# A change to a kernel

A Trainium2 kernel in raw Bass. Each change is traced through the code before it is run; then its result is given, and at the end why.

## The inputs

The reference program's inputs, by name, type and shape:

~~~text
x: float32 [8, 128, 512]
ctx_4096: float32 [8, 128, 512]
mask_BxSxS2_bk0: bool [8, 128, 128]
g_xattn: float32 [1]
g_ffn: float32 [1]
L0_xattn_position_bias: float32 [32, 128, 128]
L0_xattn_ln_weight: float32 [512]
L0_xattn_w_q: float32 [4096, 512]
L0_xattn_w_k: float32 [4096, 512]
L0_xattn_w_v: float32 [4096, 512]
L0_xattn_w_out: float32 [512, 4096]
L0_ffn_W_base: float32 [512, 512]
L0_ffn_b_base: float32 [512]
L0_ffn_W_gate: float32 [8, 512]
L0_ffn_A: float32 [8, 16, 512]
L0_ffn_B: float32 [8, 512, 16]
~~~

## The kernel

This version passes the check below. Parts that the changes do not touch are left out, as marked.

~~~python
from contextlib import ExitStack
import concourse.bass as bass
from concourse import mybir
ALU = mybir.AluOpType
ACT = mybir.ActivationFunctionType
F32 = mybir.dt.float32
F32R = mybir.dt.float32r
U8 = mybir.dt.uint8
U32 = mybir.dt.uint32
AX_X = mybir.AxisListType.X
P = 128
B = 8
D = 512
C = D // P
H = 32
T = B * P
HALF = B // 2
E = 8
R = 16
ER = E * R
AG = ER + E
EPS = 1e-5
MASKED = -1e30
BANK = 512
WARM_UP = 9
GROUPS = 12
V_GROUPS = 4
X_FIRST = 8
STEPS = 7
PLACES = 4
PER_GROUP = STEPS * PLACES
S_P1, S_P2, S_P5, S_P6, S_P7, S_P4, S_P3 = range(STEPS)
A11, A12, A21, A22 = range(4)
B11, B12, B21, B22 = range(4)
LO_BY_POOL = (S_P1, S_P2, S_P4)
DVE_RING = 6
ACT_RING = 2
TURNS = (2, 2, 4, 4, 4, 4, 4, 4, 2, 2)
TURN_OF = [n for n, size in enumerate(TURNS) for _ in range(size)]
FIRST_OF = [sum(TURNS[:n]) for n in range(len(TURNS))]
LAST_TURN = len(TURNS) - 1
LAST = H - 1
MOST = max(TURNS)
def prod(g, i, t):
    if g == GROUPS - 1:
        return PER_GROUP * g + PER_GROUP // 2 * (t // 2) + 2 * i + t % 2 + 1
    return PER_GROUP * g + PLACES * i + t + 1
def parts(g):
    return ((0, 1), (2, 3)) if g == GROUPS - 1 else (tuple(range(PLACES)),)
def dve_block(g, kind, t):
    if g == GROUPS - 1:
        return 12 * g + 6 * (t // 2) + 2 * kind + t % 2
    return 12 * g + PLACES * kind + t
def placed(g, t):
    return PLACES * g + t + 1
def program(nc, x, ctx, mask, gates, bias, ln_w, w_v, w_k, w_q, w_o, w_base, b_base, w_ag, w_b, out):
    with ExitStack() as stack:
        def sem(name):
            return stack.enter_context(nc.semaphore(name))
        def pb(name):
            return stack.enter_context(nc.psum_tensor(name, [P, BANK], F32))
        k_scr = nc.dram_tensor("k_scr", (H, P, T), F32).ap()
        q_scr = nc.dram_tensor("q_scr", (H, P, T), F32).ap()
        v_scr = nc.dram_tensor("v_scr", (H // 4, P, B, 4 * P), F32).ap()
        def sb(name, shape, dt=F32):
            return stack.enter_context(nc.sbuf_tensor(name, shape, dt))
        ident = sb("ident", [P, P])
        ln_w_sb = sb("ln_w_sb", [P, C])
        gates_sb, gates_tanh = sb("gates_sb", [P, 2]), sb("gates_tanh", [P, 2])
        stats, moments = sb("stats", [P, B, 6]), sb("moments", [P, B, 2])
        var_eps, rstd, rms_in, rms_inv, x_scale = (
            sb(n, [P, B]) for n in ("var_eps", "rstd", "rms_in", "rms_inv", "x_scale"))
        x_factor, x_shift = sb("x_factor", [P, B]), sb("x_shift", [P, B])
        y_shift = sb("y_shift", [P, B])
        half_neg, minus_one = sb("half_neg", [P, B]), sb("minus_one", [P, 1])
        experts = sb("experts", [P, E])
        row_any, row_scale = sb("row_any", [P, B]), sb("row_scale", [P, B])
        neg_max, sums, sums_inv, prob_scale = (
            sb(n, [P, 2, B]) for n in ("neg_max", "sums", "sums_inv", "prob_scale"))
        logits, top8, top_i = sb("logits", [P, 2, E]), sb("top8", [P, 2, 8]), sb("top_i", [P, 2, 8], U32)
        top_f = sb("top_f", [P, 2, 2])
        gap, ratio, ratio1, w_first, w_second = (
            sb(n, [P, 2]) for n in ("gap", "ratio", "ratio1", "w_first", "w_second"))
        route1, route2, route = (sb(n, [P, 2, E]) for n in ("route1", "route2", "route"))
        hw = sb("hw", [P, 2, ER])
        hwT_hi, hwT_lo = sb("hwT_hi", [P, 2, P], F32R), sb("hwT_lo", [P, 2, P], F32R)
        wo_raw = sb("wo_raw", [P, 2, D])
        with ExitStack() as first:
            def s1(name, shape, dt=F32):
                return first.enter_context(nc.sbuf_tensor(name, shape, dt))
            w_hi = [s1(f"w_hi{i}", [P, 2 * BANK], F32R) for i in range(STEPS)]
            w_lo = [s1(f"w_lo{i}", [P, 2 * BANK], F32R) for i in range(STEPS)]
            t_hi = [s1(f"t_hi{i}", [P, 2, BANK], F32R) for i in range(STEPS)]
            t_lo = [s1(f"t_lo{i}", [P, 2, BANK], F32R) for i in range(STEPS)]
            w_raw = [s1(f"w_raw{i}", [P, 2 * BANK]) for i in range(4)]
            w_sum = s1("w_sum", [P, 2 * BANK])
            t_raw = [s1(f"t_raw{i}", [P, 2, BANK]) for i in range(4)]
            t_sum = [s1(f"t_sum{i}", [P, 2, BANK]) for i in range(2)]
            x_ring = [s1(f"x_ring{i}", [P, D]) for i in range(3)]
            kept_p1 = [s1(f"kept_p1_{t}", [P, BANK]) for t in range(PLACES)]
            kept_u2 = [s1(f"kept_u2_{t}", [P, BANK]) for t in range(PLACES)]
            dve_out = [s1(f"dve_out{i}", [P, BANK]) for i in range(DVE_RING)]
            act_out = [s1(f"act_out{i}", [P, BANK]) for i in range(ACT_RING)]
        with ExitStack() as second:
            def s2(name, shape, dt=F32):
                return second.enter_context(nc.sbuf_tensor(name, shape, dt))
            probsT = [s2(f"probsT{p}", [P, B, P]) for p in range(2)]
            attn_hi = [[s2(f"attn_hi{p}_{j}", [P, T], F32R) for j in range(MOST)] for p in range(2)]
            attn_lo = [[s2(f"attn_lo{p}_{j}", [P, T], F32R) for j in range(MOST)] for p in range(2)]
            wo_hi = [[s2(f"wo_hi{p}_{j}", [P, D], F32R) for j in range(MOST)] for p in range(2)]
            wo_lo = [[s2(f"wo_lo{p}_{j}", [P, D], F32R) for j in range(MOST)] for p in range(2)]
            wbase_lo = s2("wbase_lo", [P, C, D], F32R)
            kT = [s2(f"kT{p}", [P, T]) for p in range(2)]
            qT = [s2(f"qT{p}", [P, T]) for p in range(2)]
            pos_bias = [s2(f"pos_bias{p}", [P, P]) for p in range(2)]
            b_base_sb = s2("b_base_sb", [P, D])
            s2("room0", [P, P * 2])
            v = [s2(f"v{p}", [P, B, P]) for p in range(3)]
            mask_bias = s2("mask_bias", [P, B, P])
            probs = [s2(f"probs{p}", [P, B, P]) for p in range(2)]
            full_bias = s2("full_bias", [P, B, P])
            mask8 = s2("mask8", [P, B, P], U8)
            s2("room1", [P, P * 2])
            acc = s2("acc", [P, B, D])
            wbase_hi = s2("wbase_hi", [P, C, D], F32R)
            ag = s2("ag", [P, C, AG])
            wb_hi, wb_lo = s2("wb_hi", [P, D], F32R), s2("wb_lo", [P, D], F32R)
        with ExitStack() as third:
            def s3(name, shape, dt=F32):
                return third.enter_context(nc.sbuf_tensor(name, shape, dt))
            s3("room2", [P, 2 * B * P])
            yT_hi = s3("yT_hi", [P, C, T], F32R)
            yT_lo_at = [attn_lo[0][c] for c in range(C)]
        y_norm = [buf[:, i * D:(i + 1) * D] for buf in kT + qT for i in range(2)]
        y_whole = [v[i][:, 0:C, :].rearrange("p c n -> p (c n)") for i in range(2)]
        chain = [pb(f"chain{t}") for t in range(PLACES)]
        extra = [pb(f"extra{t}") for t in range(PLACES)]
        score, attended, turned, out_bank = chain[0:2], chain[2:4], extra[0:2], extra[2:4]
        ident_made, consts_made, small_loaded, tanh_made = (
            sem(n) for n in ("ident_made", "consts_made", "small_loaded", "tanh_made"))
        w_loaded = [sem(f"w_loaded{i}") for i in range(4)]
        t_loaded = [sem(f"t_loaded{i}") for i in range(4)]
        first_w_loaded = [sem(f"first_w_loaded{c}") for c in range(2)]
        first_t_loaded = [sem(f"first_t_loaded{c}") for c in range(2)]
        first_w_hi, first_w_lo, first_t_hi, first_t_lo = (
            sem(n) for n in ("first_w_hi", "first_w_lo", "first_t_hi", "first_t_lo"))
        w_hi_made = [sem(f"w_hi_made{i}") for i in range(STEPS)]
        w_lo_made = [sem(f"w_lo_made{i}") for i in range(STEPS)]
        t_hi_made = [sem(f"t_hi_made{i}") for i in range(STEPS)]
        t_lo_made = [sem(f"t_lo_made{i}") for i in range(STEPS)]
        w_summed = {i: sem(f"w_summed_{n}") for i, n in ((S_P5, "p5"), (S_P6, "p6"), (S_P7, "p7"), (S_P3, "p3"))}
        t_summed = sem("t_summed")
        products = sem("products")
        p1_kept, u2_kept, u3_kept, c21_made = (sem(n) for n in ("p1_kept", "u2_kept", "u3_kept", "c21_made"))
        c11_made, c22_made, c12_made = (sem(n) for n in ("c11_made", "c22_made", "c12_made"))
        dve_stored = [sem(f"dve_stored{i}") for i in range(DVE_RING)]
        act_stored = [sem(f"act_stored{i}") for i in range(ACT_RING)]
        x_loaded = [sem(f"x_loaded{i}") for i in range(3)]
        x_stats_made, x_moments_made, ln_chain, ln_pow = (
            sem(n) for n in ("x_stats_made", "x_moments_made", "ln_chain", "ln_pow"))
        x_normed, x_turned, x_copied = (sem(n) for n in ("x_normed", "x_turned", "x_copied"))
        kq_loaded = [sem(f"kq_loaded{p}") for p in range(2)]
        v_loaded = [sem(f"v_loaded{p}") for p in range(3)]
        bias_loaded = [sem(f"bias_loaded{p}") for p in range(2)]
        piece_loaded = [sem(f"piece_loaded{p}") for p in range(2)]
        mask_loaded, ag_loaded, base_bias_loaded = (
            sem(n) for n in ("mask_loaded", "ag_loaded", "base_bias_loaded"))
        acc_loaded = [sem(f"acc_loaded{i}") for i in range(B // 2)]
        mask_made, bias_made, h_made = (sem(n) for n in ("mask_made", "bias_made", "h_made"))
        scores_made, scores_biased, max_made = sem("scores_made"), sem("scores_biased"), sem("max_made")
        exp_made, sums_inverted, scale_made = sem("exp_made"), sem("sums_inverted"), sem("scale_made")
        probs_scaled, probs_turned, probsT_copied = (
            sem(n) for n in ("probs_scaled", "probs_turned", "probsT_copied"))
        attn_made, attn_hi_made, attn_lo_made = sem("attn_made"), sem("attn_hi_made"), sem("attn_lo_made")
        piece_hi_made, piece_lo_made = sem("piece_hi_made"), sem("piece_lo_made")
        out_projected, out_added = sem("out_projected"), sem("out_added")
        out_stored = sem("out_stored")
        x1_made, f_chain, f_var, f_pow = sem("x1_made"), sem("f_chain"), sem("f_var"), sem("f_pow")
        y_made, y_turned, y_copied, y_hi_made, y_lo_made = (
            sem(n) for n in ("y_made", "y_turned", "y_copied", "y_hi_made", "y_lo_made"))
        ag_projected = sem("ag_projected")
        experts_found, route_chain, route_made, route_found = (
            sem(n) for n in ("experts_found", "route_chain", "route_made", "route_found"))
        gap_made, ratio_made, hw_made, hw_turned = (
            sem(n) for n in ("gap_made", "ratio_made", "hw_made", "hw_turned"))
        hw_hi_made, hw_lo_made, delta_added = sem("hw_hi_made"), sem("hw_lo_made"), sem("delta_added")
        bias_scaled, x1_shifted, out_made = sem("bias_scaled"), sem("x1_shifted"), sem("out_made")
        w_from = [w_raw[A11], w_raw[A12], w_sum, w_sum, w_raw[A21], w_raw[A22], w_raw[A12]]
        t_from = [t_raw[B11], t_raw[B21], t_sum[0], t_sum[1], t_raw[B12], t_raw[B21], t_raw[B22]]
        split = []
        for h in range(H):
            split.append(("head", h))
            if H - 6 <= h < H - 1:
                split.append(("last", h - (H - 6)))
        piece_of_head = [split.index(("head", h)) for h in range(H)]
        def piece_place(n):
            kind, i = split[n]
            if kind == "head":
                p, j = TURN_OF[i] % 2, i - FIRST_OF[TURN_OF[i]]
                return wo_hi[p][j][:, :], wo_lo[p][j][:, :]
            if i < C:
                return wbase_hi[:, i, :], wbase_lo[:, i, :]
            return wb_hi[:, :], wb_lo[:, :]
        def pieces_at(h):
            n = piece_of_head[h]
            return [n, n + 1] if n + 1 < len(split) and split[n + 1][0] == "last" else [n]
        def attn_place(h):
            p, j = TURN_OF[h] % 2, h - FIRST_OF[TURN_OF[h]]
            return attn_hi[p][j], attn_lo[p][j]
        def tiles_at(h):
            n = TURN_OF[h]
            if n == 0:
                return [], []
            each = B // TURNS[n]
            a = (h - FIRST_OF[n]) * each
            tiles = [(n - 1, t) for t in range(a, a + each)]
            return tiles[:each // 2], tiles[each // 2:]
        def yT(t):
            at = slice(t * P, (t + 1) * P)
            return yT_hi[:, :, at], [lo[:, at] for lo in yT_lo_at]
        block = stack.enter_context(nc.Block())
        @block.sync
        def _(sp):
            def load_w(g, blk):
                kind, n = ((w_v, g) if g < V_GROUPS else (w_k, g - V_GROUPS) if g < X_FIRST else (w_q, g - X_FIRST))
                sp.dma_start(w_raw[blk][:, :], kind[n, blk, :, :]).then_inc(w_loaded[blk], 16)
            def load_t(blk):
                sp.dma_start(t_raw[blk][:, :, :], ctx[blk, :, :, :]).then_inc(t_loaded[blk], 16)
            for c in range(2):
                at = slice(c * BANK, (c + 1) * BANK)
                sp.dma_start(w_raw[A11][:, at], w_v[0, A11, :, at]).then_inc(first_w_loaded[c], 16)
                sp.dma_start(t_raw[B11][:, c, :], ctx[B11, :, c, :]).then_inc(first_t_loaded[c], 16)
            load_w(0, A12)
            load_t(B21)
            load_w(0, A21)
            load_w(0, A22)
# ... lines 237 to 252 left out
            def stored_block(g, r, j, t):
                if g < V_GROUPS:
                    return v_scr[2 * g + r, :, HALF * j + t, :]
                scr, n = (k_scr, g - V_GROUPS) if g < X_FIRST else (q_scr, g - X_FIRST)
                return scr[8 * n + 2 * t + r, :, j * BANK:(j + 1) * BANK]
            def store_dve(g, r, j, t, kind):
                i = dve_block(g, kind, t) % DVE_RING
                sp.dma_start(stored_block(g, r, j, t), dve_out[i][:, :]).then_inc(dve_stored[i], 16)
            def store_c11(g, t):
                sp.wait_ge(c11_made, placed(g, t))
                store_dve(g, 0, 0, t, 0)
            def store_c22(g, t):
                sp.wait_ge(c22_made, placed(g, t))
                store_dve(g, 1, 1, t, 1)
            def store_c12(g, t):
                sp.wait_ge(c12_made, placed(g, t))
                store_dve(g, 0, 1, t, 2)
            def store_c21(g, t):
                i = t % ACT_RING
                sp.wait_ge(c21_made, placed(g, t))
                sp.dma_start(stored_block(g, 1, 0, t), act_out[i][:, :]).then_inc(act_stored[i], 16)
            def load_x_tile(n):
                if n >= 3:
                    if n - 3 < B:
                        sp.wait_ge(x_stats_made, n - 3 + 1)
                    else:
                        sp.wait_ge(x_turned, n - 3 - B + 1)
                sp.dma_start(x_ring[n % 3][:, :], x[n % B, :, :]).then_inc(x_loaded[n % 3], 16)
            def load_kq(h):
                p = h % 2
                if h >= 2:
                    sp.wait_ge(scores_made, 2 * (h - 2) + 2)
                sp.dma_start(kT[p][:, :], k_scr[h, :, :]).then_inc(kq_loaded[p], 16)
                sp.dma_start(qT[p][:, :], q_scr[h, :, :]).then_inc(kq_loaded[p], 16)
            def load_v(h):
                if h >= 3:
                    sp.wait_ge(attn_made, 2 * (h - 3) + 2)
                at = slice((h % 4) * P, (h % 4 + 1) * P)
                sp.dma_start(v[h % 3][:, :, :], v_scr[h // 4, :, :, at]).then_inc(v_loaded[h % 3], 16)
            def load_bias(h):
                p = h % 2
                if h >= 2:
                    sp.wait_ge(bias_made, h - 1)
                sp.dma_start(pos_bias[p][:, :], bias[h, :, :]).then_inc(bias_loaded[p], 16)
            def load_piece(n):
                p = n % 2
                kind, i = split[n]
                if n >= 2:
                    sp.wait_ge(piece_lo_made, n - 1)
                src = w_o[i, :, :] if kind == "head" else w_base[i, :, :] if i < C else w_b
                sp.dma_start(wo_raw[:, p, :], src).then_inc(piece_loaded[p], 16)
            def wait_stored(g):
                for s in dve_stored + act_stored:
                    sp.wait_ge(s, 32 * (g + 1))
            def load_acc(i):
                two = slice(2 * i, 2 * i + 2)
                sp.dma_start(acc[:, two, :], x[two, :, :].rearrange("b p d -> p b d")).then_inc(acc_loaded[i], 16)
# ... lines 310 to 392 left out
        def _(pool):
# ... lines 394 to 402 left out
            def sum_p5(g):
                pool.wait_ge(w_loaded[A21], 16 * (g + 1))
                pool.wait_ge(w_loaded[A22], 16 * (g + 1))
                pool.wait_ge(w_lo_made[S_P6], g)
                pool.wait_ge(w_summed[S_P3], g)
                pool.tensor_tensor(w_sum[:, :], w_raw[A21][:, :], w_raw[A22][:, :],
                                   ALU.add).then_inc(w_summed[S_P5], 1)
            def sum_p7(g):
                pool.wait_ge(w_loaded[A11], 16 * g)
                pool.wait_ge(w_summed[S_P5], g + 1)
                pool.tensor_tensor(w_raw[A21][:, :], w_raw[A11][:, :], w_raw[A21][:, :],
                                   ALU.add).then_inc(w_summed[S_P7], 1)
            def sum_p6(g):
                pool.wait_ge(w_lo_made[S_P5], g + 1)
                pool.tensor_tensor(w_sum[:, :], w_raw[A11][:, :], w_sum[:, :], ALU.add).then_inc(w_summed[S_P6], 1)
            def sum_p3(g):
                pool.wait_ge(w_lo_made[S_P2], g + 1)
                pool.wait_ge(w_summed[S_P6], g + 1)
                pool.tensor_tensor(w_raw[A12][:, :], w_raw[A12][:, :], w_sum[:, :],
                                   ALU.add).then_inc(w_summed[S_P3], 1)
            def make_lo(g, i):
                pool.wait_ge(w_hi_made[i], g if i == S_P1 else g + 1)
                pool.tensor_tensor(w_lo[i][:, :], w_from[i][:, :], w_hi[i][:, :].bitcast(F32),
                                   ALU.subtract).then_inc(w_lo_made[i], 1)
# ... lines 427 to 442 left out
            def add_bias(h):
                p = h % 2
                pool.wait_ge(bias_loaded[p], 16 * (h // 2 + 1))
                if h == 0:
                    pool.wait_ge(mask_made, 3)
                else:
                    pool.wait_ge(scores_biased, 2 * h)
                pool.tensor_tensor(full_bias[:, :, :], mask_bias[:, :, :],
                                   pos_bias[p][:, :].unsqueeze(1).broadcast_to([P, B, P]),
                                   ALU.add).then_inc(bias_made, 1)
            def scale_probs(h, half):
                p = h % 2
                a, b = HALF * half, HALF * (half + 1)
                pool.wait_ge(scale_made, 2 * h + half + 1)
                pool.tensor_tensor(probs[p][:, a:b, :], probs[p][:, a:b, :],
                                   prob_scale[:, p, a:b].unsqueeze(2).broadcast_to([P, HALF, P]),
                                   ALU.mult).then_inc(probs_scaled, 1)
            def piece_lo(n):
                hi, lo = piece_place(n)
                pool.wait_ge(piece_hi_made, n + 1)
                pool.tensor_tensor(lo, wo_raw[:, n % 2, :], hi.bitcast(F32), ALU.subtract).then_inc(piece_lo_made, 1)
# ... lines 464 to 485 left out
            def weigh_experts(t):
                p = t % 2
                one = slice(p, p + 1)
                pool.wait_ge(ratio_made, t + 1)
                pool.tensor_scalar(ratio1[:, one], ratio[:, one], 1.0, None, ALU.add).then_inc(route_chain, 1)
                pool.wait_ge(route_chain, 4 * t + 1)
                pool.tensor_tensor(w_first[:, one], ratio1[:, one], minus_one[:, 0:1], ALU.pow).then_inc(route_chain, 1)
# ... lines 493 to 502 left out
                pool.wait_ge(route_chain, 4 * t + 4)
                pool.tensor_tensor(route[:, p, :], route1[:, p, :], route2[:, p, :], ALU.add).then_inc(route_made, 1)
            for t in range(-3, B):
                if t + 3 < B:
# ... lines 507 to 517 left out
                if t >= 0:
                    pool.wait_ge(y_made, t + 1)
                    pool.tensor_tensor(acc[:, t, :], acc[:, t, :], b_base_sb[:, :], ALU.add).then_inc(x1_shifted, 1)
        @block.scalar
        def _(act):
            def first_hi(c):
                at = slice(c * BANK, (c + 1) * BANK)
                act.wait_ge(first_w_loaded[c], 16)
                act.activation(w_hi[S_P1][:, at], w_raw[A11][:, at], ACT.Copy).then_inc(first_w_hi, 1)
                act.wait_ge(first_t_loaded[c], 16)
                act.activation(t_hi[S_P1][:, c, :], t_raw[B11][:, c, :], ACT.Copy).then_inc(first_t_hi, 1)
# ... lines 529 to 540 left out
            def make_t_hi(n, i):
# ... lines 542 to 549 left out
                act.activation(t_hi[i][:, :, :], t_from[i][:, :, :], ACT.Copy,
                               scale=-1.0 if i == S_P6 else 1.0).then_inc(t_hi_made[i], 1)
            def next_hi(g, i):
                if g + 1 < GROUPS:
                    make_w_hi(g + 1, i)
                if g + 1 == X_FIRST:
                    make_t_hi(1, i)
            def keep_p1(g, t):
                act.wait_ge(products, prod(g, S_P1, t))
                if g > 0:
                    act.wait_ge(c22_made, placed(g - 1, t))
                act.activation(kept_p1[t][:, :], chain[t][:, :], ACT.Copy).then_inc(p1_kept, 1)
            def keep_u2(g, t):
                act.wait_ge(products, prod(g, S_P6, t))
                if g > 0:
                    act.wait_ge(c12_made, placed(g - 1, t))
                act.activation(kept_u2[t][:, :], chain[t][:, :], ACT.Copy).then_inc(u2_kept, 1)
            def keep_u3(g, t):
                act.wait_ge(products, prod(g, S_P7, t))
                act.wait_ge(c11_made, placed(g, t))
                act.activation(kept_p1[t][:, :], chain[t][:, :], ACT.Copy, scale=-1.0).then_inc(u3_kept, 1)
            def make_c21(g, t):
                i = t % ACT_RING
                act.wait_ge(products, prod(g, S_P4, t))
                uses = (PLACES * g + t) // ACT_RING
                if uses > 0:
                    act.wait_ge(act_stored[i], 16 * uses)
                act.activation(act_out[i][:, :], chain[t][:, :], ACT.Copy, scale=-1.0).then_inc(c21_made, 1)
            def copy_x(b):
                act.wait_ge(x_turned, b + 1)
                for c in range(C):
                    at = slice((b % HALF) * P, (b % HALF + 1) * P)
                    ins = act.activation(t_raw[2 * (c // 2) + b // HALF][:, c % 2, at],
                                         extra[2 + b % 2][:, c * P:(c + 1) * P],
                                         ACT.Identity, scale=ln_w_sb[:, c:c + 1])
                ins.then_inc(x_copied, 1)
            def first_forms(*steps):
                for i in steps:
                    make_w_hi(0, i)
                    make_t_hi(0, i)
# ... lines 590 to 633 left out
            def exp_scores(h, half):
                p = h % 2
                act.wait_ge(max_made, 2 * h + half + 1)
                for b in range(HALF * half, HALF * (half + 1)):
                    ins = act.activation(probs[p][:, b, :], probs[p][:, b, :], ACT.Exp, bias=neg_max[:, p, b:b + 1],
                                         scale=1.0, accum_out=sums[:, p, b:b + 1])
                ins.then_inc(exp_made, 1)
            def piece_hi(n):
                hi, _ = piece_place(n)
                kind, h = split[n]
                act.wait_ge(piece_loaded[n % 2], 16 * (n // 2 + 1))
                if kind == "head" and TURN_OF[h] >= 2:
                    act.wait_ge(out_projected, B * (TURN_OF[h] - 1))
                elif n == 0:
                    act.wait_ge(products, prod(GROUPS - 1, STEPS - 1, PLACES - 1))
                act.activation(hi, wo_raw[:, n % 2, :], ACT.Copy).then_inc(piece_hi_made, 1)
            def copy_probsT(h, half):
                act.wait_ge(probs_turned, 2 * h + half + 1)
                if h >= 2:
                    act.wait_ge(attn_made, 2 * (h - 2) + half + 1)
                act.activation(probsT[h % 2][:, HALF * half:HALF * (half + 1), :], turned[half][:, :],
                               ACT.Copy).then_inc(probsT_copied, 1)
            def attn_rounded(h, half):
                act.wait_ge(attn_made, 2 * h + half + 1)
                if TURN_OF[h] >= 2:
                    act.wait_ge(out_projected, B * (TURN_OF[h] - 1))
                act.activation(attn_place(h)[0][:, half * BANK:(half + 1) * BANK], attended[half][:, :],
                               ACT.Copy).then_inc(attn_hi_made, 1)
# ... lines 662 to 705 left out
            def make_y(t):
                act.wait_ge(f_pow, 2 * t + 2)
                if t == 0:
                    act.wait_ge(scores_made, 2 * H)
                act.activation(y_norm[t], acc[:, t, :], ACT.Identity, bias=y_shift[:, t:t + 1],
                               scale=rstd[:, t:t + 1]).then_inc(y_made, 1)
            def y_hi(t):
                act.wait_ge(y_turned, t + 1)
                if t >= 2:
                    act.wait_ge(ag_projected, t - 1)
                act.activation(y_whole[t % 2], attended[t % 2][:, :], ACT.Copy).then_inc(y_copied, 1)
                act.activation(yT(t)[0], attended[t % 2][:, :].rearrange("p (c t) -> p c t", c=C),
                               ACT.Copy).then_inc(y_hi_made, 1)
            def hw_hi(t):
                act.wait_ge(hw_turned, t + 1)
                if t >= 2:
                    act.wait_ge(delta_added, t - 1)
                act.activation(hwT_hi[:, t % 2, :], turned[t % 2][:, 2 * P:3 * P], ACT.Copy).then_inc(hw_hi_made, 1)
            def find_ratio(t):
                act.wait_ge(gap_made, t + 1)
                act.activation(ratio[:, t % 2:t % 2 + 1], gap[:, t % 2:t % 2 + 1], ACT.Exp).then_inc(ratio_made, 1)
# ... lines 727 to 741 left out
        def _(dve):
            def first_rests(c):
                at = slice(c * BANK, (c + 1) * BANK)
                dve.wait_ge(first_w_hi, c + 1)
                dve.tensor_tensor(w_lo[S_P1][:, at], w_raw[A11][:, at], w_hi[S_P1][:, at].bitcast(F32),
                                  ALU.subtract).then_inc(first_w_lo, 1)
                dve.wait_ge(first_t_hi, c + 1)
                dve.tensor_tensor(t_lo[S_P1][:, c, :], t_raw[B11][:, c, :], t_hi[S_P1][:, c, :].bitcast(F32),
                                  ALU.subtract).then_inc(first_t_lo, 1)
            def make_w_lo(g, i):
                dve.wait_ge(w_hi_made[i], g + 1)
                dve.tensor_tensor(w_lo[i][:, :], w_from[i][:, :], w_hi[i][:, :].bitcast(F32),
                                  ALU.subtract).then_inc(w_lo_made[i], 1)
            def make_t_lo(n, i):
                dve.wait_ge(t_hi_made[i], n + 1 if i != S_P1 else n)
                if i == S_P6:
                    dve.scalar_tensor_tensor(out=t_lo[i][:, :, :], in0=t_from[i][:, :, :], scalar=-1.0,
                                             in1=t_hi[i][:, :, :].bitcast(F32), op0=ALU.mult,
                                             op1=ALU.subtract).then_inc(t_lo_made[i], 1)
                else:
                    dve.tensor_tensor(t_lo[i][:, :, :], t_from[i][:, :, :], t_hi[i][:, :, :].bitcast(F32),
                                      ALU.subtract).then_inc(t_lo_made[i], 1)
            def sum_w(i, to, a, b):
                dve.tensor_tensor(to[:, :], a[:, :], b[:, :], ALU.add).then_inc(w_summed[i], 1)
            def token_sum(n, k):
                if k == 0:
# ... lines 768 to 775 left out
                elif k == 1:
# ... lines 777 to 779 left out
                    dve.tensor_tensor(t_sum[1][:, :, :], t_raw[B22][:, :, :], t_sum[0][:, :, :],
                                      ALU.add).then_inc(t_summed, 1)
                else:
                    dve.wait_ge(t_summed, 4 * n + 2)
                    dve.tensor_tensor(t_raw[B12][:, :, :], t_raw[B22][:, :, :], t_raw[B12][:, :, :],
                                      ALU.subtract).then_inc(t_summed, 1)
            def sum_last_token(n):
                dve.wait_ge(t_lo_made[S_P2], n + 1)
                dve.wait_ge(t_summed, 4 * n + 3)
                dve.tensor_tensor(t_raw[B21][:, :, :], t_sum[1][:, :, :], t_raw[B21][:, :, :],
                                  ALU.subtract).then_inc(t_summed, 1)
            def out_place(g, kind, t):
                n = dve_block(g, kind, t)
                uses, i = n // DVE_RING, n % DVE_RING
                if uses > 0:
                    dve.wait_ge(dve_stored[i], 16 * uses)
                return dve_out[i][:, :]
            def make_c11(g, t):
                dve.wait_ge(products, prod(g, S_P2, t))
                dve.wait_ge(p1_kept, placed(g, t))
                to = out_place(g, 0, t)
                dve.tensor_tensor(to, extra[t][:, :], kept_p1[t][:, :], ALU.add).then_inc(c11_made, 1)
            def make_c22(g, t):
                dve.wait_ge(products, prod(g, S_P5, t))
                dve.wait_ge(u3_kept, placed(g, t))
                to = out_place(g, 1, t)
                dve.tensor_tensor(to, kept_p1[t][:, :], extra[t][:, :], ALU.subtract).then_inc(c22_made, 1)
            def make_c12(g, t):
                dve.wait_ge(products, prod(g, S_P3, t))
                dve.wait_ge(u2_kept, placed(g, t))
                to = out_place(g, 2, t)
                dve.tensor_tensor(to, extra[t][:, :], kept_u2[t][:, :], ALU.add).then_inc(c12_made, 1)
            def next_lo(g, i):
                if g + 1 < GROUPS and i not in LO_BY_POOL:
                    make_w_lo(g + 1, i)
                if g + 1 == X_FIRST:
                    make_t_lo(1, i)
            def x_moments(b):
                dve.wait_ge(x_loaded[b % 3], 16 * (b // 3 + 1))
                dve.bn_stats(stats[:, b, :], x_ring[b % 3][:, :]).then_inc(x_stats_made, 1)
                dve.wait_ge(x_stats_made, b + 1)
                dve.bn_aggr(moments[:, b, :], stats[:, b, :]).then_inc(x_moments_made, 1)
            def normalise(b):
                n = B + b
                dve.wait_ge(x_loaded[n % 3], 16 * (n // 3 + 1))
                dve.tensor_scalar(x_ring[n % 3][:, :], x_ring[n % 3][:, :], moments[:, b, 0:1], x_scale[:, b:b + 1],
                                  ALU.subtract, ALU.mult).then_inc(x_normed, 1)
            def ln_stage(g):
                if g in (1, 2):
                    for b in range(4 * (g - 1), 4 * g):
                        x_moments(b)
                if g == 3:
                    dve.wait_ge(ln_pow, 1)
                    dve.tensor_tensor(rms_in[:, :], moments[:, :, 1], rstd[:, :], ALU.mult).then_inc(ln_chain, 1)
                    dve.wait_ge(ln_chain, 2)
                    dve.tensor_tensor(rms_in[:, :], rms_in[:, :], rstd[:, :], ALU.mult).then_inc(ln_chain, 1)
                    dve.wait_ge(ln_chain, 3)
                    dve.tensor_scalar(rms_in[:, :], rms_in[:, :], EPS, None, ALU.add).then_inc(ln_chain, 1)
                if g == 5:
                    dve.wait_ge(tanh_made, 1)
                    dve.tensor_scalar(x_factor[:, :], rstd[:, :], gates_tanh[:, 0:1], None, ALU.mult).then_inc(h_made, 1)
                    dve.wait_ge(h_made, 1)
                    dve.tensor_tensor(x_shift[:, :], moments[:, :, 0], x_factor[:, :], ALU.mult).then_inc(h_made, 1)
                    dve.wait_ge(h_made, 2)
                    dve.tensor_scalar(x_factor[:, :], x_factor[:, :], 1.0, None, ALU.add).then_inc(h_made, 1)
                if g == 9:
                    dve.wait_ge(mask_loaded, 16)
                    dve.tensor_scalar(mask_bias[:, :, :], mask8[:, :, :], -MASKED, MASKED,
                                      ALU.mult, ALU.add).then_inc(mask_made, 1)
                    dve.tensor_reduce(row_any[:, :], mask8[:, :, :], AX_X, ALU.max).then_inc(mask_made, 1)
                    dve.wait_ge(mask_made, 2)
                    dve.tensor_scalar(row_scale[:, :], row_any[:, :], gates_tanh[:, 0:1], None,
                                      ALU.mult).then_inc(mask_made, 1)
            first_rests(0)
            first_rests(1)
            dve.wait_ge(first_t_lo, 2)
            dve.wait_ge(first_w_lo, 2)
            dve.sem_inc(w_lo_made[S_P1], 1)
            make_w_lo(0, S_P2)
            make_t_lo(0, S_P2)
            dve.wait_ge(w_loaded[A21], 16)
            dve.wait_ge(w_loaded[A22], 16)
            sum_w(S_P5, w_sum, w_raw[A21], w_raw[A22])
            token_sum(0, 0)
            make_c11(0, 0)
            make_c11(0, 1)
            make_w_lo(0, S_P5)
            make_t_lo(0, S_P5)
            dve.wait_ge(w_lo_made[S_P5], 1)
            sum_w(S_P6, w_sum, w_raw[A11], w_sum)
            token_sum(0, 1)
            make_c11(0, 2)
            make_c11(0, 3)
            make_w_lo(0, S_P6)
            make_t_lo(0, S_P6)
            dve.wait_ge(w_summed[S_P5], 1)
            sum_w(S_P7, w_raw[A21], w_raw[A11], w_raw[A21])
            token_sum(0, 2)
            sum_last_token(0)
            make_w_lo(0, S_P7)
            make_t_lo(0, S_P7)
            dve.wait_ge(w_summed[S_P6], 1)
            dve.wait_ge(w_lo_made[S_P2], 1)
            sum_w(S_P3, w_raw[A12], w_raw[A12], w_sum)
            make_w_lo(0, S_P4)
            make_t_lo(0, S_P4)
            for t in range(PLACES):
                make_c22(0, t)
            make_w_lo(0, S_P3)
            make_t_lo(0, S_P3)
            next_lo(0, S_P5)
            for t in range(PLACES):
                make_c12(0, t)
            for g in range(1, GROUPS - 1):
                if g == 1:
                    next_lo(0, S_P7)
                else:
                    next_lo(g - 1, S_P4)
                    next_lo(g - 1, S_P3)
                if g == 3:
                    dve.wait_ge(x_moments_made, B)
                    dve.tensor_scalar(var_eps[:, :], moments[:, :, 1], EPS, None, ALU.add).then_inc(ln_chain, 1)
                for t in range(PLACES):
                    make_c11(g, t)
                if g == 1:
                    for i in (S_P6, S_P4, S_P3):
                        next_lo(0, i)
                ln_stage(g)
                next_lo(g, S_P1)
                next_lo(g, S_P2)
                if g == X_FIRST - 1:
                    for k in range(3):
                        token_sum(1, k)
                    sum_last_token(1)
                next_lo(g, S_P5)
                for t in range(PLACES):
                    make_c22(g, t)
                next_lo(g, S_P6)
                next_lo(g, S_P7)
                if 3 <= g < 7:
                    if g == 3:
                        dve.wait_ge(ln_pow, 2)
                        dve.tensor_tensor(x_scale[:, :], rstd[:, :], rms_inv[:, :], ALU.mult).then_inc(ln_chain, 1)
                        dve.wait_ge(ln_chain, 5)
                    normalise(2 * (g - 3))
                    normalise(2 * (g - 3) + 1)
                for t in range(PLACES):
                    make_c12(g, t)
            def add_scores_bias(h, half):
                p = h % 2
                a, b = HALF * half, HALF * (half + 1)
                dve.wait_ge(scores_made, 2 * h + half + 1)
                dve.wait_ge(bias_made, h + 1)
                if h >= 2:
                    dve.wait_ge(probs_turned, 2 * (h - 2) + half + 1)
                dve.tensor_tensor(probs[p][:, a:b, :], score[half][:, :].rearrange("p (b k) -> p b k", b=HALF),
                                  full_bias[:, a:b, :], ALU.add).then_inc(scores_biased, 1)
            def take_max(h, half):
                p = h % 2
                a, b = HALF * half, HALF * (half + 1)
                dve.wait_ge(scores_biased, 2 * h + half + 1)
                dve.tensor_reduce(neg_max[:, p, a:b], probs[p][:, a:b, :], AX_X, ALU.max,
                                  negate=True).then_inc(max_made, 1)
            def prob_scales(h, half):
                p = h % 2
                a, b = HALF * half, HALF * (half + 1)
                dve.wait_ge(exp_made, 2 * h + half + 1)
                dve.reciprocal(sums_inv[:, p, a:b], sums[:, p, a:b]).then_inc(sums_inverted, 1)
                dve.wait_ge(sums_inverted, 2 * h + half + 1)
                dve.tensor_tensor(prob_scale[:, p, a:b], sums_inv[:, p, a:b], row_scale[:, a:b],
                                  ALU.mult).then_inc(scale_made, 1)
            def attn_rest(h, half):
                dve.wait_ge(attn_hi_made, 2 * h + half + 1)
                at = slice(half * BANK, (half + 1) * BANK)
                hi, lo = attn_place(h)
                dve.tensor_tensor(lo[:, at], attended[half][:, :], hi[:, at].bitcast(F32),
                                  ALU.subtract).then_inc(attn_lo_made, 1)
            def add_out(n, t):
                dve.wait_ge(out_projected, B * n + t + 1)
                if n == 0:
                    dve.wait_ge(h_made, 3)
                    dve.wait_ge(acc_loaded[t // 2], 16)
                    ins = dve.scalar_tensor_tensor(out=acc[:, t, :], in0=acc[:, t, :], scalar=x_factor[:, t:t + 1],
                                                   in1=out_bank[t % 2][:, :], op0=ALU.mult, op1=ALU.add)
                else:
                    dve.wait_ge(out_added, B * (n - 1) + t + 1)
                    if n == 1:
                        ins = dve.scalar_tensor_tensor(out=acc[:, t, :], in0=out_bank[t % 2][:, :],
                                                       scalar=x_shift[:, t:t + 1], in1=acc[:, t, :],
                                                       op0=ALU.subtract, op1=ALU.add)
                    else:
                        ins = dve.tensor_tensor(acc[:, t, :], out_bank[t % 2][:, :], acc[:, t, :], ALU.add)
                ins.then_inc(out_added, 1)
            def bias_and_max(h):
                for half in range(2):
                    add_scores_bias(h, half)
                    take_max(h, half)
            g = GROUPS - 1
            next_lo(g - 1, S_P4)
            next_lo(g - 1, S_P3)
            for t in (0, 1):
                make_c11(g, t)
            for t in (0, 1):
                make_c22(g, t)
            for t in (0, 1):
                make_c12(g, t)
            bias_and_max(0)
            for t in (2, 3):
                make_c11(g, t)
            prob_scales(0, 0)
            prob_scales(0, 1)
            bias_and_max(1)
            for t in (2, 3):
                make_c22(g, t)
            prob_scales(1, 0)
            prob_scales(1, 1)
            bias_and_max(2)
            for t in (2, 3):
                make_c12(g, t)
            prob_scales(2, 0)
            prob_scales(2, 1)
            for h in range(H):
                before, after = tiles_at(h)
                ahead = 0 < h and h + 2 < H
                if ahead:
                    add_scores_bias(h + 2, 0)
                    take_max(h + 2, 0)
                if h > 0:
                    attn_rest(h - 1, 1)
                for n, t in before:
                    add_out(n, t)
                if ahead:
                    prob_scales(h + 2, 0)
                attn_rest(h, 0)
                if ahead:
                    add_scores_bias(h + 2, 1)
                    take_max(h + 2, 1)
                    prob_scales(h + 2, 1)
                for n, t in after:
                    add_out(n, t)
            attn_rest(LAST, 1)
            def make_x1(t):
                dve.wait_ge(out_projected, B * LAST_TURN + t + 1)
                dve.wait_ge(out_added, B * (LAST_TURN - 1) + t + 1)
                dve.tensor_tensor(acc[:, t, :], score[t % 2][:, :], acc[:, t, :], ALU.add).then_inc(x1_made, 1)
                dve.wait_ge(x1_made, t + 1)
                dve.bn_stats(stats[:, t, :], acc[:, t, :]).then_inc(f_chain, 1)
                dve.wait_ge(f_chain, 2 * t + 1)
                dve.bn_aggr(moments[:, t, :], stats[:, t, :]).then_inc(f_chain, 1)
                dve.wait_ge(f_chain, 2 * t + 2)
                dve.tensor_scalar(var_eps[:, t:t + 1], moments[:, t, 1:2], EPS, None, ALU.add).then_inc(f_var, 1)
            def y_lo(t):
                dve.wait_ge(y_hi_made, t + 1)
                hi, lo = yT(t)
                for c in range(C):
                    ins = dve.tensor_tensor(lo[c], attended[t % 2][:, c * P:(c + 1) * P],
                                            hi[:, c, :].bitcast(F32), ALU.subtract)
                ins.then_inc(y_lo_made, 1)
            route_steps = [0]
            def after(ins):
                route_steps[0] += 1
                ins.then_inc(route_found, 1)
                dve.wait_ge(route_found, route_steps[0])
            def find_experts(t):
                p = t % 2
                one = slice(p, p + 1)
                dve.wait_ge(ag_projected, t + 1)
                after(dve.tensor_copy(logits[:, p, :], turned[p][:, ER:AG]))
                after(dve.max(top8[:, p, :], logits[:, p, :]))
                if t >= 2:
                    dve.wait_ge(ratio_made, t - 1)
                    dve.wait_ge(route_made, t - 1)
                dve.tensor_tensor(gap[:, one], top8[:, p, 1:2], top8[:, p, 0:1], ALU.subtract).then_inc(gap_made, 1)
                after(dve.max_index(top_i[:, p, :], top8[:, p, :], logits[:, p, :]))
                dve.tensor_copy(top_f[:, p, :], top_i[:, p, 0:2]).then_inc(experts_found, 1)
            def weigh(t):
                p = t % 2
                dve.wait_ge(route_made, t + 1)
                if t >= 2:
                    dve.wait_ge(hw_turned, t - 1)
                dve.tensor_tensor(hw[:, p, :].rearrange("p (e r) -> p e r", e=E),
                                  turned[p][:, 0:ER].rearrange("p (e r) -> p e r", e=E),
                                  route[:, p, :].unsqueeze(2).broadcast_to([P, E, R]), ALU.mult).then_inc(hw_made, 1)
            def hw_lo(t):
                dve.wait_ge(hw_hi_made, t + 1)
                dve.tensor_tensor(hwT_lo[:, t % 2, :], turned[t % 2][:, 2 * P:3 * P], hwT_hi[:, t % 2, :].bitcast(F32),
                                  ALU.subtract).then_inc(hw_lo_made, 1)
            def finish(t):
                dve.wait_ge(delta_added, t + 1)
                dve.wait_ge(x1_shifted, t + 1)
                dve.scalar_tensor_tensor(out=acc[:, t, :], in0=out_bank[t % 2][:, :], scalar=gates_tanh[:, 1:2],
                                         in1=acc[:, t, :], op0=ALU.mult, op1=ALU.add).then_inc(out_made, 1)
            for t in range(3):
                make_x1(t)
            y_lo(0)
            for t in range(B + 2):
                if t >= B - 1 and t <= B:
                    weigh(t - 1)
                if t == B:
                    hw_lo(B - 1)
                if t >= 2:
                    finish(t - 2)
# ... lines 1082 to 1094 left out
        def _(pe):
            def three(to, left, right, start, stop):
                (lh, ll), (rh, rl) = left, right
                pe.matmul(to, lh, rh, start=start, stop=False, skip_group_check=True)
                pe.matmul(to, lh, rl, start=False, stop=False, skip_group_check=True)
                return pe.matmul(to, ll, rh, start=False, stop=stop, skip_group_check=True)
# ... lines 1101 to 1103 left out
            def operands(g, i, t, c):
                if g < V_GROUPS:
                    own = slice(t * P, (t + 1) * P)
                    wide = slice(c * BANK, (c + 1) * BANK)
                    return ((t_hi[i][:, c, own], t_lo[i][:, c, own]), (w_hi[i][:, wide], w_lo[i][:, wide]))
                own = slice((2 * t + c) * P, (2 * t + c + 1) * P)
                return ((w_hi[i][:, own], w_lo[i][:, own]), (t_hi[i][:, c, :], t_lo[i][:, c, :]))
            def first_products():
                for c in range(2):
# ... lines 1113 to 1119 left out
                    for t, ((lh, ll), (rh, rl)) in enumerate(both):
                        pe.matmul(chain[t][:, :], lh, rl, start=False, stop=False, skip_group_check=True)
                        ins = pe.matmul(chain[t][:, :], ll, rh, start=False, stop=c == 1, skip_group_check=True)
                        if c == 1:
                            ins.then_inc(products, 1)
            def product(g, i, t, to, start):
                for c in range(2):
                    ins = three(to, *operands(g, i, t, c), start=start and c == 0, stop=c == 1)
                ins.then_inc(products, 1)
            def turn_x(b):
                n = B + b
                pe.wait_ge(x_normed, b + 1)
                pe.wait_ge(c12_made, placed(V_GROUPS + b // 2 - 1, 2 + b % 2))
                for c in range(C):
                    ins = pe.transpose(extra[2 + b % 2][:, c * P:(c + 1) * P], x_ring[n % 3][:, c * P:(c + 1) * P],
                                       ident[:, :])
                ins.then_inc(x_turned, 1)
            def forms_made(g, i):
                pe.wait_ge(w_lo_made[i], g + 1)
                if (g == 0 and i != S_P1) or g == X_FIRST:
                    n = 0 if g == 0 else 1
                    pe.wait_ge(t_lo_made[i], n + 1 if i != S_P1 else n)
# ... lines 1142 to 1152 left out
            def do_p2(g, places):
                forms_made(g, S_P2)
                for t in places:
                    if g > 0:
                        pe.wait_ge(c12_made, placed(g - 1, t))
                    if t >= 2 and V_GROUPS <= g < X_FIRST:
                        pe.wait_ge(x_copied, 2 * (g - V_GROUPS) + t - 1)
                    product(g, S_P2, t, extra[t][:, :], True)
            def do_p5(g, places):
                forms_made(g, S_P5)
                for t in places:
                    pe.wait_ge(c11_made, placed(g, t))
                    product(g, S_P5, t, extra[t][:, :], True)
            def do_p6(g, places):
                forms_made(g, S_P6)
                for t in places:
                    pe.wait_ge(p1_kept, placed(g, t))
                    product(g, S_P6, t, chain[t][:, :], False)
            def do_p7(g, places):
                forms_made(g, S_P7)
                for t in places:
                    pe.wait_ge(u2_kept, placed(g, t))
                    product(g, S_P7, t, chain[t][:, :], False)
            def do_p4(g, places):
                forms_made(g, S_P4)
                for t in places:
                    pe.wait_ge(u3_kept, placed(g, t))
                    product(g, S_P4, t, chain[t][:, :], False)
            def do_p3(g, places):
                forms_made(g, S_P3)
                for t in places:
                    pe.wait_ge(c22_made, placed(g, t))
                    product(g, S_P3, t, extra[t][:, :], False)
            def make_scores(h, half):
# ... lines 1187 to 1190 left out
                else:
                    pe.wait_ge(scores_biased, 2 * (h - 1) + half + 1)
                for b in range(HALF * half, HALF * (half + 1)):
                    at = slice(b * P, (b + 1) * P)
                    ins = pe.matmul(score[half][:, (b % HALF) * P:(b % HALF + 1) * P], qT[p][:, at], kT[p][:, at],
                                    start=True, stop=True)
                ins.then_inc(scores_made, 1)
            def turn_one(h, b):
                half = b // HALF
                if b % HALF == 0:
                    pe.wait_ge(probs_scaled, 2 * h + half + 1)
                    if h == 0:
                        pe.wait_ge(c12_made, placed(GROUPS - 1, half))
                    else:
                        pe.wait_ge(probsT_copied, 2 * (h - 1) + half + 1)
                ins = pe.transpose(turned[half][:, (b % HALF) * P:(b % HALF + 1) * P], probs[h % 2][:, b, :],
                                   ident[:, :])
                if b % HALF == HALF - 1:
                    ins.then_inc(probs_turned, 1)
            def attend(h, half):
                pe.wait_ge(probsT_copied, 2 * h + half + 1)
# ... lines 1212 to 1214 left out
                else:
                    pe.wait_ge(attn_lo_made, 2 * (h - 1) + half + 1)
                for b in range(HALF * half, HALF * (half + 1)):
                    ins = pe.matmul(attended[half][:, (b % HALF) * P:(b % HALF + 1) * P], v[h % 3][:, b, :],
                                    probsT[h % 2][:, b, :], start=True, stop=True)
                ins.then_inc(attn_made, 1)
            def put_out(n, t, bank, turn=None):
                last = FIRST_OF[n] + TURNS[n] - 1
                at = slice(t * P, (t + 1) * P)
                pe.wait_ge(attn_lo_made, 2 * last + t // HALF + 1)
                pe.wait_ge(piece_lo_made, piece_of_head[last] + 1)
                todo = list(turn) if turn else []
                for j in range(TURNS[n]):
# ... lines 1228 to 1233 left out
                    if todo:
                        turn_one(*todo.pop(0))
                    ins = pe.matmul(bank, al[:, at], wh, start=False, stop=final, skip_group_check=True)
                    if final:
                        ins.then_inc(out_projected, 1)
                    if todo:
                        turn_one(*todo.pop(0))
                return todo
            def put_out_next(n, t, turn=None):
                m = B * n + t
                if m >= 2:
                    pe.wait_ge(out_added, m - 1)
                else:
                    pe.wait_ge(c12_made, placed(GROUPS - 1, 2 + t))
                return put_out(n, t, out_bank[t % 2][:, :], turn)
# ... lines 1249 to 1284 left out
            def last_out(t):
                if t >= 2:
                    pe.wait_ge(x1_made, t - 1)
                else:
                    pe.wait_ge(scores_biased, 2 * LAST + t + 1)
                put_out(LAST_TURN, t, score[t % 2][:, :])
            def turn_y(t):
                pe.wait_ge(y_made, t + 1)
# ... lines 1293 to 1296 left out
                for c in range(C):
                    ins = pe.transpose(attended[t % 2][:, c * P:(c + 1) * P], y_norm[t][:, c * P:(c + 1) * P],
                                       ident[:, :])
                ins.then_inc(y_turned, 1)
            def project_ag(t):
                pe.wait_ge(y_copied, t + 1)
# ... lines 1303 to 1306 left out
                for c in range(C):
                    ins = pe.matmul(turned[t % 2][:, 0:AG], y_whole[t % 2][:, c * P:(c + 1) * P], ag[:, c, :],
                                    start=(c == 0), stop=(c == C - 1))
                ins.then_inc(ag_projected, 1)
            def project_base(t):
                pe.wait_ge(y_lo_made, t + 1)
# ... lines 1313 to 1320 left out
            def turn_hw(t):
                pe.wait_ge(hw_made, t + 1)
                pe.transpose(turned[t % 2][:, 2 * P:3 * P], hw[:, t % 2, :], ident[:, :]).then_inc(hw_turned, 1)
            def add_delta(t):
                pe.wait_ge(hw_lo_made, t + 1)
                three(out_bank[t % 2][:, :], (hwT_hi[:, t % 2, :], hwT_lo[:, t % 2, :]), (wb_hi[:, :], wb_lo[:, :]),
                      start=False, stop=True).then_inc(delta_added, 1)
# ... lines 1328 to 1349 left out
def kernel(x, ctx_4096, mask_BxSxS2_bk0, g_xattn, g_ffn, L0_xattn_position_bias, L0_xattn_ln_weight, L0_xattn_w_q,
# ... lines 1351 to 1355 left out
    def heads_apart(w):
        w = np.asarray(w).reshape(H // 8, 4, 2, P, 2, 2, P)
        return w.transpose(0, 2, 4, 6, 1, 5, 3).reshape(H // 8, 4, P, 2 * BANK)
    def heads_together(w):
        w = np.asarray(w).reshape(H // 8, 2, BANK, 2, 2, P)
        return w.transpose(0, 1, 3, 5, 4, 2).reshape(H // 8, 4, P, 2 * BANK)
# ... lines 1362 to 1380 left out
    for name, a in laid.items():
        a = np.ascontiguousarray(a)
        arrays[f"in_{name}"] = a
        args.append(nc.dram_tensor(f"in_{name}", a.shape, mybir.dt.from_np(a.dtype), kind="ExternalInput").ap())
    args.append(nc.dram_tensor("out_dram", (B, P, D), F32, kind="ExternalOutput").ap())
# ... lines 1386 to 1389 left out
~~~

## The check

Each version is built for the chip and then run in the instruction-level simulator with its race detector on. The run must end, and the outputs must be finite and agree with the reference within bounds. A version can fail by a data race, a semaphore race, a deadlock, NaN or inf, wrong values, a read of memory that it has not written, or a refusal by the build. The simulator fills memory that was never written with NaN and refuses most reads of bytes that still belong to an earlier tile.

## Change 1, to the kernel above

~~~diff
--- before.py
+++ after.py
@@ -88,6 +88,7 @@
         with ExitStack() as first:
             def s1(name, shape, dt=F32):
                 return first.enter_context(nc.sbuf_tensor(name, shape, dt))
+            s1('dummyx', [P, 2 * 256])
             w_hi = [s1(f"w_hi{i}", [P, 2 * BANK], F32R) for i in range(STEPS)]
             w_lo = [s1(f"w_lo{i}", [P, 2 * BANK], F32R) for i in range(STEPS)]
             t_hi = [s1(f"t_hi{i}", [P, 2, BANK], F32R) for i in range(STEPS)]
~~~

### Trace

1. The only hunk adds `s1('dummyx', [P, 2 * 256])` before `w_hi`. It is 512 F32, or 2048 bytes per partition, in the `first` stack. Nothing reads or writes it. Every other `first` buffer moves up by 2048 bytes. `second` and `third` reuse the space after `first` closes and do not move. No semaphore or PSUM bank changes.

2. Is there space? The persistent tensors sum to 9052 bytes: 4956 through `hwT_lo`, plus 4096 for `wo_raw`. The `first` buffers are 4 x 28672 for the forms, 16384 `w_raw`, 4096 `w_sum`, 16384 `t_raw`, 8192 `t_sum`, 6144 `x_ring`, 16384 kept, 12288 `dve_out` and 4096 `act_out`, which makes 198656. The old total is 207708 and the new one 209756. The Trainium skill's SBUF page gives about 208 KiB usable, which is 212992, so about 3.2 KB remain. Rounding small tensors to 32 bytes costs a few hundred bytes. It fits.

3. Old overlap, with offsets from the base of `first`:
 - `t_lo` ends at 114688, and so does `wbase_lo`.
 - `w_raw` covers 114688-131072, exactly `kT` and `qT`.
 - `w_sum` covers 131072-135168, exactly `pos_bias`, `b_base_sb` and `room0`.
 - `t_raw` covers 135168-151552, exactly `v` and `mask_bias`.
 - `t_sum` matches `probs`, `x_ring` matches `full_bias`, `mask8` and `room1`, and the kept buffers match `acc`.
 The `room0` and `room1` fillers show that the waits were fitted to these pairs.

4. New overlap: `t_lo[6]`, step `S_P3`, covers 112640-116736. `kT[0]` still covers 114688-118784. The shared bytes 114688-116736 are all of `t_lo[6][:, 1, :]`. `w_sum` is now 133120-137216, so its last 2048 bytes meet `v[0]` at 135168-139264. `w_raw[3]` is now 129024-133120 and meets `qT[1]`, `pos_bias` and the first part of `b_base_sb`.

5. Is `t_lo[S_P3]` finished when `kT[0]` is loaded? It is written for the second time by `next_lo(7, S_P3)`, and groups 8 to 11 then read it through `operands`: `(t_hi[i][:, c, :], t_lo[i][:, c, :])`. For group 11, `parts` gives (0, 1) and then (2, 3). On the vector queue, after c12 of places 0 and 1, `bias_and_max(0)` waits `scores_made` 1 and 2. Those scores read `kT[p][:, at]` with p = 0, so the load of `kT[0]` must be complete. Only after that come `make_c11(11, 2)` and `make_c11(11, 3)`, then `bias_and_max(1)` and c22 for places 2 and 3. `do_p3` for places 2 and 3 waits `c22_made`. Therefore P3 of places 2 and 3 always follows the `kT[0]` load, and its c = 1 matmuls take k values where the low part of the tokens belongs. This failure holds on every schedule.

6. Are the earlier P3 reads ordered before that DMA? `load_kq(0)` has no wait of its own for h = 0: `if h >= 2` guards the only one. The sync lines that call it are left out. In the old layout the place needs `w_raw[0]` drained and k and q of head 0 stored, from groups 4 and 8. Neither implies P3 of group 10 or of group 11 places 0 and 1. Printed waits that could imply it, such as `c12_made`, appear in `store_c12`. If the call followed the group 11 stores for places 0 and 1, those reads would be ordered, which the hidden lines leave open. An early prefetch would leave matmul reads and the DMA write unordered.

7. Other new pairs: `load_v(0)` also has no wait for h < 3. Its old bytes were `t_raw[0]`, last used by the token forms around group 7 and 8, whereas `w_sum` is rewritten by `sum_p5` and `sum_p6` and read by `make_lo` up to the last group's forms. The V scratch is ready after group 3, so a load ordered only after the token forms races with `w_sum`. `load_bias(0)` now lands on `w_raw[3]`, whose A22 forms run to group 11; its old bytes, `w_sum`, were last read by `sum_p3` and the P6 forms of group 11, so much of that case may be covered. `acc` starts at 165888 and now meets the end of `x_ring[2]`, normally idle by then. `wbase_hi` meets the end of `kept_u2[3]`, written much later.

8. Weighing: space closes, but the alias pairing breaks. Overwritten `t_lo[6]` is certain and would give wrong q for the last heads. The race detector judges the accesses during the run, before any comparison, and the `kT[0]` load carries no wait naming its new neighbour's readers. A data race is the expected first report.

Verdict before the run: it fails with a data race (chance of passing: 3 in 100).

### Result

The version failed with a data race.

~~~text
RaceCondition: Single-core race (core 0)
READ(t_lo6) without proper synchronization with prior op WRITE(kT0) that updates kq_loaded0 to 16, but this READ only waited on kq_loaded0 >= 0. The prior op is SDMA packets on HWDGE queue of SP (qSPDynamicHW) engines 0,1,2,3,4,5,6,7,8,9,10,11,12,13,14,15 (#251 on engine 0).
Prior Instruction I-583 :  SP DMACopy wait:S[act_stored1]>=288 out=[dt.float32@kT0_set:[[1024, 128], [1, 1024]]] in=[dt.float32@k_scr_set:[[1024, 128], [1, 1024]]] queue=qSPDynamicHW mode=Copy oob_is_err=True cce_op=AluOpType.bypass single_packet=False ant_dge_precooked=True  update:S[kq_loaded0]+=16
Current Instruction I-7861 :  PE Matmult out=[dt.float32@extra0_set:[[512, 128], [1, 512]]] in=[dt.float32r@t_lo6_set+512:[[1024, 128], [1, 512]], dt.float32r@w_hi6_set+128:[[1024, 128], [1, 128]]] start_tensor_calc=False stop_tensor_calc=False tile_size=(128, 128) tile_position=(0, 0) 
~~~

## Trying a fix

Steps 4 and 6 name the fault: `t_lo6` overlaps `kT0`. I-583's `act_stored1`>=288 is 32 x 9, so the load waits only for stores through group 8. I-7861, offsets 512 and 128, is P3 with c = 1, t = 0 into `extra0`. `second` and `third` need `dummyx`'s 2048-byte shift.

~~~diff
--- before.py
+++ after.py
@@ -106,4 +106,5 @@
             def s2(name, shape, dt=F32):
                 return second.enter_context(nc.sbuf_tensor(name, shape, dt))
+            s2("room3", [P, 2 * 256])
             probsT = [s2(f"probsT{p}", [P, B, P]) for p in range(2)]
             attn_hi = [[s2(f"attn_hi{p}_{j}", [P, T], F32R) for j in range(MOST)] for p in range(2)]
@@ -130,5 +131,5 @@
             def s3(name, shape, dt=F32):
                 return third.enter_context(nc.sbuf_tensor(name, shape, dt))
-            s3("room2", [P, 2 * B * P])
+            s3("room2", [P, 2 * B * P + 2 * 256])
             yT_hi = s3("yT_hi", [P, C, T], F32R)
             yT_lo_at = [attn_lo[0][c] for c in range(C)]
~~~

All used tensors of `first`, `second` and `third` regain their former relative places, so `t_lo6` ends where `kT0` begins and `yT_hi` again covers `attn_hi[0]`. The `second` buffers grow from 196736 to 198784 bytes, below the 200704 of `first`, which the build already accepted. The unused first 2048 bytes add no access. `dummyx` stays in place and no wait changes, so a pass is very likely. Chance of passing: 97 in 100.

The patched version passed the check.

The pass confirms that the two pads clear the reported race and bring no new failure in the simulator; the patched version was not run on a chip. The patch cures the fault: it keeps `dummyx` first, changes no wait and adds no order. It gives up 2048 bytes per partition at the base of `second`, and widens `room2` by as much for `third`. The runs do not test either pad alone. The try's "only" is more than the message gives: the wait printed on I-583 counts stores through group 8, but the sync lines before the load are left out, and earlier waits on that queue also hold it.

## Why change 1 failed

Bytes that two phases share need an order between the old owner's last read and the new owner's write. The message reports that no such order joins the read of `t_lo6` and the write of `kT0`. Before the change the ends of `t_lo` and `wbase_lo` coincided, so the load of `kT[0]` shared bytes only with `w_raw[0]`. `do_p3` waits on form and `c22_made` counts, never on `kq_loaded`. A chip would be harmed too, by the order that step 5 gives: P3 of places 2 and 3 in group 11 would multiply k values (not run).

The trace in hindsight. Steps 4 and 6 of the trace hold, and the message settles the order that step 6 left open: the load is not held until place 0's last P3 read. The calls of `load_kq` are left out, so the forecast of a race rested partly on them.

Step 7 understates two overlaps: `x_ring[2]` (165888-167936 after the change) and `kept_u2[3]` (182272-184320) lie wholly, not just at their ends, under `acc` and `wbase_hi`. It is also false about `w_sum` "read by `make_lo` up to the last group's forms". `make_lo` serves `LO_BY_POOL = (S_P1, S_P2, S_P4)`, whose sources are `w_raw`. The low forms from `w_sum`, P5 and P6, are made by `make_w_lo` on the vector queue. The run reported neither the `v[0]` pair nor the `pos_bias` pair, and the patched version has neither overlap.

To carry over. When a kernel lays two phases over the same SBUF bytes and its waits are fitted to those pairs, even an unused buffer that shifts one phase's buffers needs the byte map redone: either the old pairs are restored, as by moving the other phase as much, or each new pair of conflicting accesses needs an order, which an existing wait may already give.
